# A change to a kernel

A Trainium2 kernel in raw Bass. Each change is traced through the code before it is run; then its result is given, and at the end why.

## The inputs

From the reference program:

~~~python
kernel_name = 'mk_gnn_resnorm_d1_gnn_r64_75a801'
~~~

The reference program's inputs, by name, type and shape:

~~~text
x: float32 [100000, 128]
src: int32 [125000]
dst: int32 [125000]
L0_gnn_w1a: float32 [128, 256]
L0_gnn_b1a: float32 [128]
L0_gnn_g1: float32 [128]
L0_gnn_be1: float32 [128]
L0_gnn_rm1: float32 [128]
L0_gnn_rv1: float32 [128]
L0_gnn_w1b: float32 [128, 128]
L0_gnn_b1b: float32 [128]
L0_gnn_w2a: float32 [128, 256]
L0_gnn_b2a: float32 [128]
L0_gnn_g2: float32 [128]
L0_gnn_be2: float32 [128]
L0_gnn_rm2: float32 [128]
L0_gnn_rv2: float32 [128]
L0_gnn_w2b: float32 [128, 128]
L0_gnn_b2b: float32 [128]
~~~

## The kernel

This version passes the check below. Parts that the changes do not touch are left out, as marked.

~~~python
from contextlib import ExitStack
import concourse.bass as bass
from concourse import mybir
ALU = mybir.AluOpType
ACT = mybir.ActivationFunctionType
F32 = mybir.dt.float32
BF16 = mybir.dt.bfloat16
F16 = mybir.dt.float16
F32R = mybir.dt.float32r
I32 = mybir.dt.int32
BN_EPS = 1e-5
LN_EPS = 1e-5
NORM_EPS = 1e-12
PN = 112
TILES = 3
SUB = PN * TILES
HALVES = 2
STEP = SUB * HALVES
SLOTS = 128
ROW = 125
WROWS = 5
WIN = ROW * WROWS
class Layer:
    def __init__(self, n, sems):
        self.n = n
        self.sems = sems
    def __getitem__(self, name):
        return self.sems[name]
def exists(i, back):
    return not isinstance(i, int) or i >= back
def gnn_kernel(nc, x, src, dst, weights, out):
    N, C = x.shape
    E = src.shape[0]
    ERWS = E // ROW
    STEPS = -(-N // STEP)
    NSUB = STEPS * HALVES
    SETS = -(-NSUB // 128)
    LAST = STEPS - 1
    assert E % ROW == 0 and C == 128 and STEPS % 2 == 1 and SUB + SLOTS + 1 <= WIN - ROW
    OVERLAP = STEPS * STEP - N
    assert OVERLAP % 2 == 0
    def node0(i):
        return N - STEP if isinstance(i, int) and i == LAST else i * STEP
    def rows_of(t, i):
        return t[bass.ds(node0(i), STEP), :].rearrange("(s p t) c -> p s (t c)", s=HALVES, t=TILES)
    acc_dram = nc.dram_tensor("acc_dram", (N, C), F32, kind="Internal").ap()
    P8, W8 = ERWS // 8, 8 * ROW
    assert N % P8 == 0
    h_dram = nc.dram_tensor("h_dram", (N, C), F32, kind="Internal").ap()
    src_rows = src.rearrange("(r e) -> r e", e=ROW)
    dst_rows = dst.rearrange("(r e) -> r e", e=ROW)
    with ExitStack() as ctx:
        def sb(name, shape, dt=F32):
            return ctx.enter_context(nc.sbuf_tensor(name, shape, dt))
        def sem(name):
            return ctx.enter_context(nc.semaphore(name))
        ident = sb("ident", [128, 128])
        ones_bf = sb("ones_bf", [128, 128], BF16)
        diff_iota = sb("diff_iota", [128, 128])
        node_iota = sb("node_iota", [128, TILES, PN], F16)
# ... lines 61 to 66 left out
        wb_t = sb("wb_t", [128, 2, C])
        wp = sb("wp", [128, 2, C])
        cols = sb("cols", [128, 2, 5])
        bn_s = sb("bn_s", [128, 2])
# ... lines 71 to 75 left out
        v_rest = sb("v_rest", [1, 2, 2, C])
        v_rows = sb("v_rows", [128, 2, C], BF16)
        row_first_i = sb("row_first_i", [128, 8], I32)
        row_first = sb("row_first", [128, 8])
# ... lines 80 to 92 left out
        packed = sb("packed", [128, SETS, WIN - 1], I32)
        found = sb("found", [128, SETS, 1 + SLOTS])
        found_i = sb("found_i", [128, 2, SETS, SLOTS], I32)
        found_f = sb("found_f", [128, 3, SETS, SLOTS])
        edge_idx = sb("edge_idx", [128, NSUB // 2, 4], I32)
        edge_loc = sb("edge_loc", [128, 128 * SETS])
# ... lines 99 to 101 left out
        loc_now = sb("loc_now", [128, 2, HALVES])
        gathered = sb("gathered", [128, 2, 4, C])
        x_part = sb("x_part", [128, 2, 2, STEP], F32R)
        g_t = sb("g_t", [128, 2, 4 * SLOTS])
        act_t = sb("act_t", [128, 2, STEP])
        msg_t = sb("msg_t", [128, 2, HALVES * SLOTS])
        msg_part = sb("msg_part", [128, 2, 3, HALVES * C], BF16)
        msg_rest = sb("msg_rest", [128, 2, HALVES * C])
# ... lines 110 to 134 left out
        before = sb("before", [128, 128])
# ... lines 136 to 152 left out
        ps_x = ctx.enter_context(nc.psum_tensor("ps_x", [128, HALVES, 512], F32))
        ps_u = ctx.enter_context(nc.psum_tensor("ps_u", [128, HALVES, 512], F32))
        ps_z = ctx.enter_context(nc.psum_tensor("ps_z", [128, HALVES, 512], F32))
        ps_g = ctx.enter_context(nc.psum_tensor("ps_g", [128, 512], F32))
        ps_e = ctx.enter_context(nc.psum_tensor("ps_e", [128, 512], F32))
# ... lines 158 to 178 left out
        def layer(n):
            L = Layer(n, {what: sem(f"{what}_{n}") for what in (
                    "idx_staged", "gathers_begun",
                    "xt_ps", "gt_ps", "u_ps", "pre_ps", "mout_ps", "z0_ps", "z1_ps",
                    "xl_made", "loc_made", "onehot_made", "mout_made",
                    "mrest_made", "mmid_made", "stats_made", "sums_begun", "sums_min", "var_made",
                    "root_inverted", "rinv_made", "z0_added", "z1_added",
                    "out_begun", "out_made",
                    "xh_made", "mh_made", "gt_made", "act_made", "msg_made", "z0_relued", "z1_relued", "root_made")})
            L.sems["x_loaded"] = [sem(f"x_loaded_{n}_{s}") for s in range(2)]
            L.sems["res_loaded"] = [sem(f"res_loaded_{n}_{s}") for s in range(2)]
            L.sems["rows_gathered"] = [sem(f"rows_gathered_{n}_{s}") for s in range(2)]
            L.sems["stored"] = [sem(f"stored_{n}_{s}") for s in range(2)]
            L.sems["z_read"] = (L["z0_relued"], L["z1_relued"]) if n == 0 else (L["z0_added"], L["z1_added"])
# ... lines 193 to 195 left out
        IN = (x, h_dram)
        OUT = (h_dram, out)
        def general_layer(n):
            return Layer(n, {what: sem(f"{what}_{n}") for what in (
                "g_cleared", "g_begun", "g_ended", "g_edges_loaded", "g_rows_gathered", "g_acc_gathered", "g_scattered",
                "g_turned", "g_turned_made", "g_pre", "g_msg_made", "g_mout", "g_mout_made", "g_sum",
                "g_sum_made", "g_dve", "g_acc_loaded", "g_node_dve", "g_sums_made", "g_root_made",
                "g_out_made", "g_stored")})
        general = [general_layer(0), general_layer(1)]
        def takes_general_path(eng):
            eng.wait_ge(layers[1]["stored"][0], loads(LAST))
            eng.wait_ge(layers[1]["stored"][1], loads(LAST - 1))
            eng.wait_ge(path_chosen, 1)
            return eng.value_load(general_i[0:1, 0:1], min_val=0, max_val=1)
        def loads(i):
            return (i // 2 + 1) * 16
        def slot_loads(i, slot):
            return loads(i) if isinstance(i, int) else (i - slot) * 8 + 16
        def over_steps(eng, step):
            step(0, 0)
            step(1, 1)
            with eng.Fori(2, LAST - 1, 2) as i:
                step(i, 0)
                step(i + 1, 1)
        def over_nodes(eng):
            with eng.Fori(0, LAST) as i:
                yield i
            yield LAST
        block = ctx.enter_context(nc.Block())
        @block.sync
        def _(sp):
            sp.dma_start(row_first_i[0:ERWS // 8, :],
                         dst.rearrange("(p c e) -> p c e", c=8, e=ROW)[:, :, 0],
                         allow_slow_non_contiguous=True).then_inc(first_loaded, 16)
            sp.wait_ge(next_cleared, 1)
            sp.dma_start(all_src_i[:], src.rearrange("(p w) -> p w", w=W8)).then_inc(all_loaded, 16)
            sp.dma_start(all_dst_i[:], dst.rearrange("(p w) -> p w", w=W8)).then_inc(all_loaded, 16)
            sp.dma_start(all_next_i[0:P8 - 1, :], dst[1:E - W8 + 1].rearrange("(p w) -> p w", w=W8)).then_inc(all_loaded, 16)
            sp.dma_start(all_next_i[P8 - 1:P8, 0:W8 - 1],
                         dst[E - W8 + 1:E].rearrange("(p w) -> p w", p=1)).then_inc(all_loaded, 16)
            for n, w in enumerate(weights):
                sp.dma_start(wa_raw[:, n, :], w["wa"]).then_inc(weights_loaded, 16)
                sp.dma_start(wb_raw[:, n, :], w["wb"]).then_inc(weights_loaded, 16)
                sp.dma_start(bb_row[0:1, n, :], w["bb"].rearrange("(a c) -> a c", a=1)).then_inc(weights_loaded, 16)
                for k, name in enumerate(("ba", "g", "be", "rm", "rv")):
                    sp.dma_start(cols[:, n, k:k + 1], w[name].rearrange("(c a) -> c a", a=1),
                                 allow_slow_non_contiguous=True).then_inc(weights_loaded, 16)
            sp.wait_ge(v_split, 1)
            for k in range(3):
                sp.dma_start(v_rows[k:k + 1, :, :], v_part[0:1, k, :, :]).then_inc(v_moved, 16)
            for L in layers:
                if L.n == 1:
                    sp.wait_ge(layers[0]["stored"][0], loads(LAST))
                    sp.wait_ge(layers[0]["stored"][1], loads(LAST - 1))
                def load(i, slot):
                    if exists(i, 2):
                        sp.wait_ge(L["xt_ps"], i - 1)
                    sp.dma_start(x_in[:, slot, :, :], rows_of(IN[L.n], i)).then_inc(L["x_loaded"][slot], 16)
                def load_residual(i, slot):
                    if exists(i, 2):
                        sp.wait_ge(L["z1_added"], i - 1)
                    sp.dma_start(res_in[:, slot, :, :], rows_of(x, i)).then_inc(L["res_loaded"][slot], 16)
                def store(i, slot):
                    sp.wait_ge(L["out_made"], i + 1)
                    if isinstance(i, int) and i == LAST:
                        sp.wait_ge(L["stored"][1], loads(LAST - 1))
                    sp.dma_start(rows_of(OUT[L.n], i),
                                 y_out[:, slot, :, :].rearrange("p (s t) c -> p s (t c)", s=HALVES)
                                 ).then_inc(L["stored"][slot], 16)
                def step(i, slot):
                    load(i, slot)
                    if L.n == 1 and exists(i, 1):
                        load_residual(i - 1, 1 - slot)
                    if exists(i, 4):
                        store(i - 4, slot)
                step(0, 0)
                step(1, 1)
                step(2, 0)
                step(3, 1)
                with sp.Fori(4, LAST - 1, 2) as i:
                    step(i, 0)
                    step(i + 1, 1)
                step(LAST, 0)
                store(LAST - 3, 1)
                if L.n == 1:
                    load_residual(LAST, 0)
                for i in (LAST - 2, LAST - 1, LAST):
                    store(i, i % 2)
            with sp.If(takes_general_path(sp)):
                for G in general:
                    if G.n == 1:
                        sp.wait_ge(general[0]["g_stored"], 16 * STEPS)
                    for i in over_nodes(sp):
                        sp.dma_start(rows_of(acc_dram, i), zeros[:]).then_inc(G["g_cleared"], 16)
                        sp.wait_ge(G["g_cleared"], i * 16 + 16)
                        sp.sem_inc(G["g_ended"], 1)
                    with sp.Fori(0, ERWS) as r:
                        def edges(t, p):
                            return t[bass.ds(r, 1), :].rearrange("r e -> e r" if p == 1 else "r e -> r e")
                        sp.dma_start(e_src_i[:], edges(src_rows, 1), allow_slow_non_contiguous=True
                                     ).then_inc(G["g_edges_loaded"], 16)
                        sp.dma_start(e_dst_i[:], edges(dst_rows, 1), allow_slow_non_contiguous=True
                                     ).then_inc(G["g_edges_loaded"], 16)
                        sp.dma_start(e_row_i[:], edges(dst_rows, 0).to_broadcast([ROW, ROW])
                                     ).then_inc(G["g_edges_loaded"], 16)
                        sp.wait_ge(G["g_scattered"], r * 16 + 16)
                        sp.sem_inc(G["g_ended"], 1)
                    for i in over_nodes(sp):
                        sp.dma_start(x_in[:, 0, :, :], rows_of(acc_dram, i)).then_inc(G["g_acc_loaded"], 16)
                        sp.dma_start(res_in[:, 0, :, :], rows_of(x, i)).then_inc(G["g_acc_loaded"], 16)
                        sp.wait_ge(G["g_out_made"], i + 1)
                        sp.dma_start(rows_of(OUT[G.n], i),
                                     y_out[:, 0, :, :].rearrange("p (s t) c -> p s (t c)", s=HALVES)
                                     ).then_inc(G["g_stored"], 16)
                        sp.wait_ge(G["g_stored"], i * 16 + 16)
                        sp.sem_inc(G["g_ended"], 1)
        @block.gpsimd
        def _(pool):
            nc.gpsimd.iota(diff_iota[:], [[1, 128]], base=0, channel_multiplier=-1,
                           allow_small_or_imprecise_dtypes=True)
            nc.gpsimd.iota(base_row[:], [[SUB, 128 * SETS]], base=0, channel_multiplier=0,
                           allow_small_or_imprecise_dtypes=True)
            for s in range(SETS):
                nc.gpsimd.iota(base_col[:, s:s + 1], [[0, 1]], base=SUB * 128 * s, channel_multiplier=SUB,
                               allow_small_or_imprecise_dtypes=True)
            nc.gpsimd.iota(node_iota[:], [[1, TILES], [TILES, PN]], base=0, channel_multiplier=0,
                           allow_small_or_imprecise_dtypes=True).then_inc(consts_made, 1)
            pool.wait_ge(consts_made, 1)
            nc.gpsimd.memset(node_iota[0:1, :, :], -1.0).then_inc(consts_made, 1)
            pool.wait_ge(win_idx_made, 1)
            for s in range(SETS):
                for r in range(WROWS):
                    for rows, win in ((src_rows, win_src_i), (dst_rows, win_dst_i)):
                        nc.gpsimd.indirect_dma_start(
                            out=win[:, s, r * ROW:(r + 1) * ROW], out_offset=None, in_=rows,
                            in_offset=bass.IndirectOffsetOnAxis(ap=win_idx[:, s, r:r + 1], axis=0),
                        ).then_inc(win_loaded[s], 16)
            pool.wait_ge(index_made, 3)
            for L in layers:
                if L.n == 1:
                    pool.wait_ge(layers[0]["stored"][0], loads(LAST))
                    pool.wait_ge(layers[0]["stored"][1], loads(LAST - 1))
                def gather(i, slot):
                    if exists(i, 2):
                        pool.wait_ge(L["rows_gathered"][slot], slot_loads(i, slot) * 4 - 64)
                    nc.gpsimd.tensor_copy(idx_now[:, slot, :], edge_idx[:, bass.ds(i, 1), :].rearrange(
                        "p i k -> p (i k)")).then_inc(L["idx_staged"], 1)
                    if exists(i, 2):
                        pool.wait_ge(L["gt_ps"], i - 1)
                    pool.wait_ge(L["idx_staged"], i + 1)
                    pool.sem_inc(L["gathers_begun"], 1)
                    for k in range(4):
                        nc.gpsimd.indirect_dma_start(
                            out=gathered[:, slot, k, :], out_offset=None, in_=IN[L.n],
                            in_offset=bass.IndirectOffsetOnAxis(ap=idx_now[:, slot, k:k + 1], axis=0),
                        ).then_inc(L["rows_gathered"][slot], 16)
                over_steps(pool, gather)
                gather(LAST, 0)
            with pool.If(takes_general_path(pool)):
                for G in general:
                    pool.wait_ge(G["g_cleared"], 16 * STEPS)
                    with pool.Fori(0, ERWS) as r:
                        pool.wait_ge(G["g_edges_loaded"], r * 48 + 48)
                        pool.sem_inc(G["g_begun"], 1)
                        for k, idx in enumerate((e_src_i, e_dst_i)):
                            nc.gpsimd.indirect_dma_start(
                                out=e_rows[:, k, :], out_offset=None, in_=IN[G.n],
                                in_offset=bass.IndirectOffsetOnAxis(ap=idx[:, 0:1], axis=0),
                            ).then_inc(G["g_rows_gathered"], 16)
                        nc.gpsimd.indirect_dma_start(
                            out=e_acc[:], out_offset=None, in_=acc_dram,
                            in_offset=bass.IndirectOffsetOnAxis(ap=e_dst_i[:, 0:1], axis=0),
                        ).then_inc(G["g_acc_gathered"], 16)
                        pool.wait_ge(G["g_sum_made"], r + 1)
                        pool.sem_inc(G["g_begun"], 1)
                        nc.gpsimd.indirect_dma_start(
                            out=acc_dram, out_offset=bass.IndirectOffsetOnAxis(ap=e_put_i[:, 0:1], axis=0),
                            in_=e_new[:], in_offset=None, bounds_check=N - 1, oob_is_err=False,
                        ).then_inc(G["g_scattered"], 16)
                        pool.wait_ge(G["g_scattered"], r * 16 + 16)
        @block.tensor
        def _(pe):
            pe.wait_ge(weights_loaded, 16 * 16)
            pe.wait_ge(dve_setup, 1)
            for n in range(2):
                for k, w in enumerate((wa_raw[:, n, 0:C], wa_raw[:, n, C:2 * C], wb_raw[:, n, :])):
                    last = nc.tensor.transpose(ps_x[:, n, k * C:(k + 1) * C], w, ident[:])
            last.then_inc(w_turned, 1)
            pe.wait_ge(rows_below, 1)
            for s in range(SETS):
                for c in range(8):
                    last = nc.tensor.matmul(ps_g[:, s:s + 1], below[0:ERWS // 8, c, s * 128:(s + 1) * 128],
                                            ones_bf[0:ERWS // 8, 0:1], start=(c == 0), stop=(c == 7))
            last.then_inc(rows_counted, 1)
            pe.wait_ge(v_made, 1)
            for n in range(2):
                last = nc.tensor.matmul(ps_u[0:1, n, 0:C], bn_t[:, n:n + 1], wb_t[:, n, :], start=True, stop=True)
            last.then_inc(v_made, 1)
            pe.wait_ge(found_made, 1)
            for k, ps in enumerate((ps_x[:, 0, :], ps_x[:, 1, :], ps_g)):
                for s in range(SETS):
                    last = nc.tensor.transpose(ps[:, s * 128:(s + 1) * 128], found_f[:, k, s, :], ident[:])
            last.then_inc(found_turned, 1)
            pe.wait_ge(faults_counted, 1)
            nc.tensor.matmul(ps_e[0:1, 0:2 + SETS], ones_f[:], faults[:], start=True, stop=True).then_inc(faults_summed, 1)
            pe.wait_ge(path_chosen, 1)
            pe.wait_ge(v_moved, 48)
            pe.wait_ge(index_made, 3)
            for L in layers:
                n = L.n
                def turn(i, slot):
                    pe.wait_ge(L["x_loaded"][slot], slot_loads(i, slot))
                    for s in range(HALVES):
                        for t in range(TILES):
                            last = nc.tensor.transpose(ps_x[:, s, t * PN:(t + 1) * PN],
                                                       x_in[:, slot, s, t * C:(t + 1) * C], ident[0:PN, 0:PN])
                    last.then_inc(L["xt_ps"], 1)
                    pe.wait_ge(L["rows_gathered"][slot], slot_loads(i, slot) * 4)
                    for k in range(4):
                        last = nc.tensor.transpose(ps_g[:, k * SLOTS:(k + 1) * SLOTS], gathered[:, slot, k, :], ident[:])
                    last.then_inc(L["gt_ps"], 1)
                def first_products(i, slot):
                    pe.wait_ge(L["gt_made"], i + 1)
                    pre = ps_e[:, 0:HALVES * SLOTS]
                    nc.tensor.matmul(pre, wr_t[:, n, :], g_t[:, slot, 0:2 * SLOTS], start=True, stop=False)
                    nc.tensor.matmul(pre, wd_t[:, n, :], g_t[:, slot, 2 * SLOTS:], start=False,
                                     stop=True).then_inc(L["pre_ps"], 1)
                    pe.wait_ge(L["xh_made"], i + 1)
                    pe.wait_ge(L["xl_made"], i + 1)
                    for w, k in ((0, 0), (0, 1), (1, 0)):
                        for s in range(HALVES):
                            last = nc.tensor.matmul(ps_u[:, s, 0:SUB], wl_part[:, n, w, :],
                                                    x_part[:, slot, k, s * SUB:(s + 1) * SUB],
                                                    start=(w + k == 0), stop=(w == 1))
                    last.then_inc(L["u_ps"], 1)
                def message_products(i, slot):
                    pe.wait_ge(L["msg_made"], i + 1)
                    for s in range(HALVES):
                        o = ps_e[:, (2 + s) * C:(3 + s) * C]
                        nc.tensor.matmul(o, msg_t[:, slot, s * SLOTS:(s + 1) * SLOTS], wp[:, n, :], start=True, stop=False)
                        last = nc.tensor.matmul(o, ones_bf[:], v_rows[:, n, :], start=False, stop=True)
                    last.then_inc(L["mout_ps"], 1)
                def node_products(i, slot, s):
                    if s == 0:
                        pe.wait_ge(L["act_made"], i + 1)
                        pe.wait_ge(L["onehot_made"], i + 1)
                        pe.wait_ge(L["mout_made"], i + 1)
                    if exists(i, 1):
                        pe.wait_ge(L["z_read"][s], i)
                    for t in range(TILES):
                        at = s * SUB + t * PN
                        nc.tensor.matmul(ps_z[0:PN, s, t * C:(t + 1) * C], act_t[:, slot, at:at + PN], wp[:, n, :],
                                         start=(t == 0), stop=False)
                    for t in range(TILES):
                        for k in range(3):
                            last = nc.tensor.matmul(ps_z[0:PN, s, t * C:(t + 1) * C],
                                                    onehot[:, slot, s, t * PN:(t + 1) * PN],
                                                    msg_part[:, slot, k, s * C:(s + 1) * C],
                                                    start=False, stop=(t == TILES - 1 and k == 2))
                    last.then_inc(L["z_ps"][s], 1)
                def step(i, slot):
                    turn(i + 1, 1 - slot)
                    node_products(i, slot, 0)
                    first_products(i + 1, 1 - slot)
                    message_products(i + 1, 1 - slot)
                    node_products(i, slot, 1)
                turn(0, 0)
                first_products(0, 0)
                message_products(0, 0)
                over_steps(pe, step)
                node_products(LAST, 0, 0)
                node_products(LAST, 0, 1)
            with pe.If(takes_general_path(pe)):
                for G in general:
                    n = G.n
                    with pe.Fori(0, ERWS) as r:
                        pe.wait_ge(G["g_rows_gathered"], r * 32 + 32)
                        for k in range(2):
                            last = nc.tensor.transpose(ps_g[:, k * 128:k * 128 + ROW], e_rows[:, k, :], ident[0:ROW, 0:ROW])
                        last.then_inc(G["g_turned"], 1)
                        pe.wait_ge(G["g_turned_made"], r + 1)
                        nc.tensor.matmul(ps_e[:, 0:ROW], wr_t[:, n, :], e_rows_t[:, 0, 0:ROW], start=True, stop=False)
                        nc.tensor.matmul(ps_e[:, 0:ROW], wd_t[:, n, :], e_rows_t[:, 1, 0:ROW], start=False,
                                         stop=True).then_inc(G["g_pre"], 1)
                        pe.wait_ge(G["g_msg_made"], r + 1)
                        nc.tensor.matmul(ps_u[0:ROW, 0, 0:C], e_msg_t[:, 0:ROW], wp[:, n, :], start=True, stop=False)
                        nc.tensor.matmul(ps_u[0:ROW, 0, 0:C], ones_bf[:, 0:ROW], v_rows[:, n, :], start=False,
                                         stop=True).then_inc(G["g_mout"], 1)
                        pe.wait_ge(G["g_mout_made"], r + 1)
                        nc.tensor.matmul(ps_z[0:ROW, 0, 0:C], e_same[:], e_out[:], start=True,
                                         stop=True).then_inc(G["g_sum"], 1)
        @block.scalar
        def _(act):
            act.wait_ge(act_setup, 1)
            nc.scalar.activation(bn_t[:], bn_u[:], ACT.Sqrt).then_inc(act_setup, 1)
            for L in layers:
                n = L.n
                bias = cols[:, n, 0:1]
                def turn(i, slot):
                    act.wait_ge(L["xt_ps"], i + 1)
                    nc.scalar.activation(x_part[:, slot, 0, :].rearrange("p (s c) -> p s c", s=HALVES),
                                         ps_x[:, :, 0:SUB], ACT.Copy).then_inc(L["xh_made"], 1)
                    act.wait_ge(L["gt_ps"], i + 1)
                    nc.scalar.activation(g_t[:, slot, :], ps_g[:], ACT.Copy).then_inc(L["gt_made"], 1)
                def relu_messages(i, slot):
                    act.wait_ge(L["pre_ps"], i + 1)
                    nc.scalar.activation(msg_t[:, slot, :].rearrange("p (s e) -> p s e", s=HALVES)[:, :, 1:],
                                         ps_e[:, 0:HALVES * SLOTS].rearrange("p (s e) -> p s e", s=HALVES)[:, :, 1:],
                                         ACT.Relu, bias=bias).then_inc(L["msg_made"], 1)
                def relu_nodes(i, slot):
                    act.wait_ge(L["mout_ps"], i + 1)
                    nc.scalar.activation(msg_part[:, slot, 0, :], ps_e[:, 2 * C:4 * C], ACT.Copy).then_inc(L["mh_made"], 1)
                    act.wait_ge(L["u_ps"], i + 1)
                    nc.scalar.activation(act_t[:, slot, :].rearrange("p (s c) -> p s c", s=HALVES), ps_u[:, :, 0:SUB],
                                         ACT.Relu, bias=bias).then_inc(L["act_made"], 1)
                def relu_out(i, slot, s):
                    act.wait_ge(L["z_ps"][s], i + 1)
                    if exists(i, 2) and s == 0:
                        act.wait_ge(L["out_made"], i - 1)
                    nc.scalar.activation(z_relu[:, slot, s * TILES:(s + 1) * TILES, :].rearrange("p t c -> p (t c)"),
                                         ps_z[0:PN, s, 0:TILES * C], ACT.Relu).then_inc(L["z_read"][s], 1)
                def root_of(i, slot):
                    act.wait_ge(L["sums_min"], i + 1)
                    nc.scalar.activation(root[:, slot, :], sumsq_min[:, slot, :], ACT.Sqrt).then_inc(L["root_made"], 1)
                def normalise(i, slot, s):
                    if s == 0:
                        act.wait_ge(L["rinv_made"], i + 1)
                        if exists(i, 2):
                            act.wait_ge(L["stored"][slot], slot_loads(i, slot) - 16)
                    for t in range(s * TILES, (s + 1) * TILES):
                        last = nc.scalar.activation(y_out[:, slot, t, :], y_sum[:, slot, t, :], ACT.Identity,
                                                    bias=shift[:, slot, t:t + 1], scale=rinv[:, slot, t:t + 1])
                    last.then_inc(L["out_begun" if s == 0 else "out_made"], 1)
                def step(i, slot):
                    turn(i + 1, 1 - slot)
                    if n == 0:
                        if exists(i, 1):
                            root_of(i - 1, 1 - slot)
                        relu_out(i, slot, 0)
                    elif exists(i, 2):
                        normalise(i - 2, slot, 1)
                    if n == 1 and exists(i, 1):
                        root_of(i - 1, 1 - slot)
                    relu_messages(i + 1, 1 - slot)
                    relu_nodes(i + 1, 1 - slot)
                    if n == 0:
                        relu_out(i, slot, 1)
                    elif exists(i, 1):
                        normalise(i - 1, 1 - slot, 0)
                turn(0, 0)
                relu_messages(0, 0)
                relu_nodes(0, 0)
                over_steps(act, step)
                if n == 0:
                    root_of(LAST - 1, 1)
                    relu_out(LAST, 0, 0)
                    relu_out(LAST, 0, 1)
                    root_of(LAST, 0)
                else:
                    normalise(LAST - 2, 0, 1)
                    root_of(LAST - 1, 1)
                    normalise(LAST - 1, 1, 0)
                    normalise(LAST - 1, 1, 1)
                    root_of(LAST, 0)
                    normalise(LAST, 0, 0)
                    normalise(LAST, 0, 1)
            with act.If(takes_general_path(act)):
                for G in general:
                    with act.Fori(0, ERWS) as r:
                        act.wait_ge(G["g_turned"], r + 1)
                        nc.scalar.activation(e_rows_t[:, :, 0:ROW], ps_g[:, 0:256].rearrange(
                            "p (k e) -> p k e", k=2)[:, :, 0:ROW], ACT.Copy).then_inc(G["g_turned_made"], 1)
                        act.wait_ge(G["g_pre"], r + 1)
                        nc.scalar.activation(e_msg_t[:, 0:ROW], ps_e[:, 0:ROW], ACT.Relu,
                                             bias=cols[:, G.n, 0:1]).then_inc(G["g_msg_made"], 1)
                    for i in over_nodes(act):
                        act.wait_ge(G["g_sums_made"], i + 1)
                        nc.scalar.activation(root[:, 0, :], sumsq_min[:, 0, :], ACT.Sqrt).then_inc(G["g_root_made"], 1)
        @block.vector
        def _(dve):
            done = [0]
            def link(ins):
                done[0] += 1
                ins.then_inc(dve_setup, 1)
                dve.wait_ge(dve_setup, done[0])
            V = nc.vector
            dve.wait_ge(consts_made, 2)
            V.memset(all_next_i[:], N).then_inc(next_cleared, 1)
            V.memset(ones_bf[:], 1.0)
            V.memset(ones_f[:], 1.0)
            V.memset(zeros[:], 0.0)
            V.memset(found[:, :, 0:1], 0.0)
            V.memset(msg_t[:], 0.0)
            V.memset(faults[:], 0.0)
            V.tensor_scalar(before[:], diff_iota[:], 0.0, None, ALU.is_lt)
            V.memset(v_rows[:], 0.0)
            link(V.tensor_scalar(ident[:], diff_iota[:], 0.0, None, ALU.is_equal))
            for v, gap in ((base_row, base_gap), (base_col, base_cgap)):
                link(V.tensor_scalar(gap[:], v[:], float(LAST * STEP), -float(OVERLAP), ALU.is_ge, ALU.mult))
                link(V.tensor_tensor(gap[:], gap[:], v[:], ALU.add))
                link(V.tensor_scalar(v[:], gap[:], float(N - SUB), None, ALU.min))
            dve.wait_ge(first_loaded, 16)
            q = ERWS // 8
            link(V.tensor_copy(row_first[0:q, :], row_first_i[0:q, :]))
            for c in range(8):
                last = V.tensor_scalar(below[0:q, c, :], base_row[0:q, :], row_first[0:q, c:c + 1], None, ALU.is_gt)
            last.then_inc(rows_below, 1)
            dve.wait_ge(rows_counted, 1)
            link(V.tensor_scalar(win_row[:], ps_g[:, 0:SETS], 1.0, 0.0, ALU.subtract, ALU.max))
            link(V.tensor_scalar(win_row[:], win_row[:], float(ERWS - WROWS), None, ALU.min))
            for r in range(WROWS):
                last = V.tensor_scalar(win_idx[:, :, r], win_row[:], float(r), None, ALU.add)
            last.then_inc(win_idx_made, 1)
            dve.wait_ge(all_loaded, 64)
            V.tensor_copy(all_src[:], all_src_i[:])
            V.tensor_copy(all_dst[:], all_dst_i[:])
            link(V.tensor_copy(all_next[:], all_next_i[:]))
            V.tensor_tensor(all_src[:], all_src[:], all_dst[:], ALU.is_equal)
            link(V.tensor_tensor(all_next[:], all_next[:], all_dst[:], ALU.subtract))
            link(V.tensor_scalar(all_dst[:], all_next[:], 0.0, None, ALU.is_gt))
            V.tensor_tensor_reduce(all_flag[:], all_src[:], all_dst[:], 1.0, 0.0, ALU.mult, ALU.add, faults[0:P8, 1:2])
            link(V.tensor_scalar(all_next[:], all_next[:], 0.0, None, ALU.is_lt))
            V.tensor_reduce(faults[0:P8, 0:1], all_next[:], mybir.AxisListType.X, ALU.add)
            link(V.tensor_scalar(faults[0:P8, 1:2], faults[0:P8, 1:2], float(N // P8), None, ALU.subtract))
            dve.wait_ge(weights_loaded, 16 * 16)
            V.tensor_scalar(bn_u[:], cols[:, :, 4], BN_EPS, None, ALU.add).then_inc(act_setup, 1)
            dve.wait_ge(w_turned, 1)
            for n in range(2):
                for k, w in enumerate((wl_t, wr_t, wb_t)):
                    last = V.tensor_copy(w[:, n, :], ps_x[:, n, k * C:(k + 1) * C])
            link(last)
            link(V.tensor_copy(wl_part[:, :, 0, :], wl_t[:]))
            V.tensor_tensor(wl_part[:, :, 1, :], wl_t[:], wl_part[:, :, 0, :].bitcast(F32), ALU.subtract)
            dve.wait_ge(act_setup, 2)
            link(V.reciprocal(bn_u[:], bn_t[:]))
            link(V.tensor_tensor(bn_s[:], bn_u[:], cols[:, :, 1], ALU.mult))
            link(V.tensor_tensor(bn_u[:], bn_s[:], cols[:, :, 3], ALU.mult))
            V.tensor_tensor(bn_t[:], cols[:, :, 2], bn_u[:], ALU.subtract).then_inc(v_made, 1)
            for n in range(2):
                V.tensor_tensor(wd_t[:, n, :], wl_t[:, n, :], wr_t[:, n, :], ALU.subtract)
                V.tensor_scalar(wp[:, n, :], wb_t[:, n, :], bn_s[:, n:n + 1], None, ALU.mult)
            dve.wait_ge(v_made, 2)
            link(V.tensor_tensor(v_row[:], ps_u[0:1, :, 0:C], bb_row[:], ALU.add))
            link(V.tensor_copy(v_part[0:1, 0], v_row[:]))
            link(V.tensor_tensor(v_rest[0:1, 0], v_row[:], v_part[0:1, 0], ALU.subtract))
            link(V.tensor_copy(v_part[0:1, 1], v_rest[0:1, 0]))
            link(V.tensor_tensor(v_rest[0:1, 1], v_rest[0:1, 0], v_part[0:1, 1], ALU.subtract))
            V.tensor_copy(v_part[0:1, 2], v_rest[0:1, 1]).then_inc(v_split, 1)
            M = WIN - 1
            for s in range(SETS):
                dve.wait_ge(win_loaded[s], 2 * WROWS * 16)
                V.tensor_copy(win_src[:, s, :], win_src_i[:, s, :])
                link(V.tensor_copy(win_dst[:, s, :], win_dst_i[:, s, :]))
                link(V.tensor_tensor(win_a[:, s, 0:M], win_dst[:, s, 0:M], win_dst[:, s, 1:], ALU.not_equal))
                link(V.tensor_tensor(win_b[:, s, 0:M], win_dst[:, s, 0:M], win_src[:, s, 0:M], ALU.is_equal))
                link(V.tensor_tensor(win_b[:, s, 0:M], win_a[:, s, 0:M], win_b[:, s, 0:M], ALU.mult))
                link(V.tensor_scalar(win_a[:, s, 0:M], win_b[:, s, 0:M], -1.0, 1.0, ALU.mult, ALU.add))
                link(V.tensor_scalar(win_dst[:, s, 0:M], win_dst[:, s, 0:M], base_col[:, s:s + 1], None, ALU.subtract))
                link(V.scalar_tensor_tensor(win_b[:, s, 0:M], win_dst[:, s, 0:M], 0.0, win_a[:, s, 0:M],
                                            ALU.is_ge, ALU.mult))
                link(V.scalar_tensor_tensor(win_a[:, s, 0:M], win_dst[:, s, 0:M], float(SUB), win_b[:, s, 0:M],
                                            ALU.is_lt, ALU.mult))
                V.scalar_tensor_tensor(win_dst_i[:, s, 0:M], win_dst[:, s, 0:M], 2049.0, win_a[:, s, 0:M],
                                       ALU.add, ALU.mult)
                link(V.tensor_tensor(win_src_i[:, s, 0:M], win_src[:, s, 0:M], win_a[:, s, 0:M], ALU.mult))
                link(V.scalar_tensor_tensor(packed[:, s, :], win_dst_i[:, s, 0:M], 17, win_src_i[:, s, 0:M],
                                            ALU.logical_shift_left, ALU.bitwise_or))
            start = done[0]
            for r in range(SLOTS // 8):
                for s in range(SETS):
                    if r:
                        dve.wait_ge(dve_setup, start + (2 * r - 1) * SETS + s + 1)
                    V.max(found[:, s, 8 * r + 1:8 * r + 9], packed[:, s, :].bitcast(F32)).then_inc(dve_setup, 1)
                for s in range(SETS):
                    dve.wait_ge(dve_setup, start + 2 * r * SETS + s + 1)
                    V.match_replace(packed[:, s, :].bitcast(F32), found[:, s, 8 * r + 1:8 * r + 9],
                                    packed[:, s, :].bitcast(F32), 0.0).then_inc(dve_setup, 1)
            done[0] = start + 2 * SETS * SLOTS // 8
            dve.wait_ge(dve_setup, done[0])
            for s in range(SETS):
                last = V.tensor_reduce(faults[:, 2 + s:3 + s], packed[:, s, :].bitcast(F32), mybir.AxisListType.X, ALU.max)
            link(last)
            V.tensor_tensor(faults[:, 2:], faults[:, 2:], found[:, :, SLOTS], ALU.max)
            bits = found[:, :, 0:SLOTS].bitcast(I32)
            V.tensor_scalar(found_i[:, 0], bits, (1 << 17) - 1, None, ALU.bitwise_and)
            link(V.tensor_scalar(found_i[:, 1], bits, 17, 2047, ALU.logical_shift_right, ALU.bitwise_and))
# ... lines 682 to 689 left out
            V.tensor_copy(edge_idx[:, :, 0:2], ps_x[:, 0, 0:NSUB].rearrange("p (i h) -> p i h", h=2)).then_inc(index_made, 1)
            V.tensor_copy(edge_idx[:, :, 2:4], ps_g[:, 0:NSUB].rearrange("p (i h) -> p i h", h=2)).then_inc(index_made, 1)
            V.tensor_copy(edge_loc[:, 0:NSUB], ps_x[:, 1, 0:NSUB]).then_inc(index_made, 1)
            dve.wait_ge(index_made, 3)
            dve.wait_ge(faults_summed, 1)
            link(V.tensor_copy(faults_sum[:], ps_e[0:1, 0:2 + SETS]))
            link(V.tensor_tensor(faults_sum[:], faults_sum[:], faults_sum[:], ALU.mult))
            link(V.tensor_reduce(faults_all[:], faults_sum[:], mybir.AxisListType.X, ALU.max))
            V.tensor_scalar(general_i[:], faults_all[:], 1.0, None, ALU.min).then_inc(path_chosen, 1)
            dve.wait_ge(path_chosen, 1)
            for L in layers:
                n = L.n
                def mark(i, slot):
                    if exists(i, 2):
                        dve.wait_ge(L["z1_ps"], i - 1)
                    V.tensor_copy(loc_now[:, slot, :], edge_loc[:, bass.ds(i * 2, 2)]).then_inc(L["loc_made"], 1)
                    dve.wait_ge(L["loc_made"], i + 1)
                    for h in range(HALVES):
                        last = V.tensor_scalar(onehot[:, slot, h, :], node_iota[:].rearrange("p t q -> p (t q)"),
                                               loc_now[:, slot, h:h + 1], None, ALU.is_equal)
                    last.then_inc(L["onehot_made"], 1)
                def turn(i, slot):
                    dve.wait_ge(L["xh_made"], i + 1)
                    V.tensor_tensor(x_part[:, slot, 1, :].rearrange("p (s c) -> p s c", s=HALVES), ps_x[:, :, 0:SUB],
                                    x_part[:, slot, 0, :].bitcast(F32).rearrange("p (s c) -> p s c", s=HALVES),
                                    ALU.subtract).then_inc(L["xl_made"], 1)
                def messages(i, slot):
                    dve.wait_ge(L["mh_made"], i + 1)
                    V.tensor_tensor(msg_rest[:, slot, :], ps_e[:, 2 * C:4 * C], msg_part[:, slot, 0, :],
                                    ALU.subtract).then_inc(L["mrest_made"], 1)
                    dve.wait_ge(L["mrest_made"], i + 1)
                    V.tensor_copy(msg_part[:, slot, 1, :], msg_rest[:, slot, :]).then_inc(L["mmid_made"], 1)
                    dve.wait_ge(L["mmid_made"], i + 1)
                    V.tensor_tensor(msg_part[:, slot, 2, :], msg_rest[:, slot, :], msg_part[:, slot, 1, :],
                                    ALU.subtract).then_inc(L["mout_made"], 1)
                def square_sums(i, slot, s):
                    dve.wait_ge(L["z_read"][s], i + 1)
                    for t in range(s * TILES, (s + 1) * TILES):
                        last = V.tensor_tensor_reduce(squares[:, slot, t, :], z_relu[:, slot, t, :], z_relu[:, slot, t, :],
                                                      1.0, 0.0, ALU.mult, ALU.add, sumsq[:, slot, t:t + 1])
                    if s == 1:
                        last.then_inc(L["stats_made"], 1)
                def floor(i, slot):
                    dve.wait_ge(L["stats_made"], i + 1)
                    V.tensor_scalar(sumsq_min[:, slot, :], sumsq[:, slot, :], NORM_EPS ** 2, None,
                                    ALU.max).then_inc(L["sums_min"], 1)
                def residual(i, slot, s):
                    dve.wait_ge(L["z_ps"][s], i + 1)
                    if s == 0:
                        dve.wait_ge(L["res_loaded"][slot], slot_loads(i, slot))
                    if exists(i, 2):
                        dve.wait_ge(L["out_begun" if s == 0 else "out_made"], i - 1)
# ... lines 742 to 748 left out
                def variances(i, slot):
                    dve.wait_ge(L["stats_made"], i + 1)
                    dve.sem_inc(L["sums_begun"], 1)
                    for t in range(HALVES * TILES):
                        last = V.bn_aggr(meanvar[:, slot, t, :], stats[:, slot, t, :])
                    last.then_inc(L["var_made"], 1)
                    dve.wait_ge(L["var_made"], i + 1)
                    V.tensor_scalar(sumsq_min[:, slot, :], meanvar[:, slot, :, 1], LN_EPS, None,
                                    ALU.add).then_inc(L["sums_min"], 1)
                def inverse_root(i, slot):
                    dve.wait_ge(L["root_made"], i + 1)
                    V.reciprocal(rinv[:, slot, :], root[:, slot, :]).then_inc(L["root_inverted"], 1)
                def normalise(i, slot):
                    if exists(i, 2):
                        dve.wait_ge(L["stored"][slot], slot_loads(i, slot) - 16)
                    dve.wait_ge(L["root_inverted"], i + 1)
                    V.tensor_tensor(y_out[:, slot, :, :], z_relu[:, slot, :, :],
                                    rinv[:, slot, :].unsqueeze(2).to_broadcast([PN, HALVES * TILES, C]),
                                    ALU.mult).then_inc(L["out_made"], 1)
                def shift_of(i, slot):
                    dve.wait_ge(L["root_inverted"], i + 1)
                    V.scalar_tensor_tensor(shift[:, slot, :], meanvar[:, slot, :, 0], -1.0, rinv[:, slot, :],
                                           ALU.mult, ALU.mult).then_inc(L["rinv_made"], 1)
# ... lines 772 to 821 left out
            with dve.If(takes_general_path(dve)):
                for G in general:
# ... lines 824 to 826 left out
                        def link_edge(ins):
                            at[0] += 1
                            ins.then_inc(G["g_dve"], 1)
                            dve.wait_ge(G["g_dve"], r * 7 + at[0])
# ... lines 831 to 843 left out
                    T = HALVES * TILES
# ... lines 845 to 847 left out
                        def link_node(ins):
                            at[0] += 1
                            ins.then_inc(G["g_node_dve"], 1)
                            dve.wait_ge(G["g_node_dve"], i * (3 + n) + at[0])
# ... lines 852 to 883 left out
_W = ("wa", "ba", "g", "be", "rm", "rv", "wb", "bb")
_NAMES = [{"wa": f"L0_gnn_w{n}a", "ba": f"L0_gnn_b{n}a", "g": f"L0_gnn_g{n}", "be": f"L0_gnn_be{n}",
           "rm": f"L0_gnn_rm{n}", "rv": f"L0_gnn_rv{n}", "wb": f"L0_gnn_w{n}b", "bb": f"L0_gnn_b{n}b"} for n in (1, 2)]
_INS = ["x", "src", "dst"] + [d[k] for d in _NAMES for k in _W]
def kernel(**inputs):
# ... lines 889 to 891 left out
    from concourse.bass_utils import run_bass_kernel_spmd as _run
    nc = _bacc.Bacc("TRN2", target_bir_lowering=False, num_devices=1)
    arrays, aps = {}, {}
    for name in _INS:
        a = _np.ascontiguousarray(inputs[name])
        arrays[f"in_{name}_dram"] = a
        aps[name] = nc.dram_tensor(f"in_{name}_dram", a.shape, _mybir.dt.from_np(a.dtype), kind="ExternalInput").ap()
    out = nc.dram_tensor("out_dram", inputs["x"].shape, _mybir.dt.float32, kind="ExternalOutput").ap()
# ... lines 900 to 903 left out
~~~

## The check

Each version is built for the chip and then run in the instruction-level simulator with its race detector on. The run must end, and the outputs must be finite and agree with the reference within bounds. A version can fail by a data race, a semaphore race, a deadlock, NaN or inf, wrong values, a read of memory that it has not written, or a refusal by the build. The simulator fills memory that was never written with NaN and refuses most reads of bytes that still belong to an earlier tile. The race detector takes semaphore waits and drains, with what follows from them, as order. Queue order serves between TensorE's matmuls and transposes, except in the row-tile case below; on another engine it does not order a compute instruction's write after an earlier compute instruction's read, whatever the distance. It also counts as data races, when nothing orders them, two engines on one PSUM bank and 32-partition quadrant, reads included; two matmuls from different row tiles of one tiling mode into one bank and quadrant; and two Pool instructions in which different Q7 cores both read or both write the same 16 partitions, the cores being counted from each operand's start partition. A wait on an engine's compute instruction covers its earlier compute instructions. Most reads of SBUF or PSUM bytes last written under another tensor's name are refused, padding included.

## Change 1, to the kernel above

~~~diff
--- before.py
+++ after.py
@@ -404,16 +404,16 @@
             for L in layers:
                 n = L.n
                 def turn(i, slot):
+                    pe.wait_ge(L["rows_gathered"][slot], slot_loads(i, slot) * 4)
+                    for k in range(4):
+                        last = nc.tensor.transpose(ps_g[:, k * SLOTS:(k + 1) * SLOTS], gathered[:, slot, k, :], ident[:])
+                    last.then_inc(L["gt_ps"], 1)
                     pe.wait_ge(L["x_loaded"][slot], slot_loads(i, slot))
                     for s in range(HALVES):
                         for t in range(TILES):
                             last = nc.tensor.transpose(ps_x[:, s, t * PN:(t + 1) * PN],
                                                        x_in[:, slot, s, t * C:(t + 1) * C], ident[0:PN, 0:PN])
                     last.then_inc(L["xt_ps"], 1)
-                    pe.wait_ge(L["rows_gathered"][slot], slot_loads(i, slot) * 4)
-                    for k in range(4):
-                        last = nc.tensor.transpose(ps_g[:, k * SLOTS:(k + 1) * SLOTS], gathered[:, slot, k, :], ident[:])
-                    last.then_inc(L["gt_ps"], 1)
                 def first_products(i, slot):
                     pe.wait_ge(L["gt_made"], i + 1)
                     pre = ps_e[:, 0:HALVES * SLOTS]
@@ -430,10 +430,11 @@
                     last.then_inc(L["u_ps"], 1)
                 def message_products(i, slot):
                     pe.wait_ge(L["msg_made"], i + 1)
+                    nc.tensor.matmul(ps_e[:, 2 * C:4 * C].rearrange("p (s c) -> p s c", s=HALVES), ones_bf[:],
+                                     v_rows[:, n:n + 1, :].to_broadcast([128, HALVES, C]), start=True, stop=False)
                     for s in range(HALVES):
-                        o = ps_e[:, (2 + s) * C:(3 + s) * C]
-                        nc.tensor.matmul(o, msg_t[:, slot, s * SLOTS:(s + 1) * SLOTS], wp[:, n, :], start=True, stop=False)
-                        last = nc.tensor.matmul(o, ones_bf[:], v_rows[:, n, :], start=False, stop=True)
+                        last = nc.tensor.matmul(ps_e[:, (2 + s) * C:(3 + s) * C], msg_t[:, slot, s * SLOTS:(s + 1) * SLOTS],
+                                                wp[:, n, :], start=False, stop=(s == HALVES - 1))
                     last.then_inc(L["mout_ps"], 1)
                 def node_products(i, slot, s):
                     if s == 0:
@@ -492,11 +493,11 @@
                 n = L.n
                 bias = cols[:, n, 0:1]
                 def turn(i, slot):
+                    act.wait_ge(L["gt_ps"], i + 1)
+                    nc.scalar.activation(g_t[:, slot, :], ps_g[:], ACT.Copy).then_inc(L["gt_made"], 1)
                     act.wait_ge(L["xt_ps"], i + 1)
                     nc.scalar.activation(x_part[:, slot, 0, :].rearrange("p (s c) -> p s c", s=HALVES),
                                          ps_x[:, :, 0:SUB], ACT.Copy).then_inc(L["xh_made"], 1)
-                    act.wait_ge(L["gt_ps"], i + 1)
-                    nc.scalar.activation(g_t[:, slot, :], ps_g[:], ACT.Copy).then_inc(L["gt_made"], 1)
                 def relu_messages(i, slot):
                     act.wait_ge(L["pre_ps"], i + 1)
                     nc.scalar.activation(msg_t[:, slot, :].rearrange("p (s e) -> p s e", s=HALVES)[:, :, 1:],
~~~

### Trace

1. Hunks.
- Hunk 1: PE `turn` now waits on `rows_gathered` and transposes into `ps_g` (`gt_ps`) first, then waits on `x_loaded` and transposes into `ps_x` (`xt_ps`).
- Hunk 2: `message_products` writes the bias once, one matmul over `ps_e[:, 256:512]` with a broadcast `v_rows` operand and `start=True`, then two `msg_t` matmuls with `start=False`.
- Hunk 3: ACT `turn` copies `ps_g` to `g_t` (`gt_made`) first, then `ps_x` to `x_part[:, slot, 0]` (`xh_made`).

2. Reuse of `ps_g` and `ps_x` on PE. `turn(1)` writes `ps_g`, last read by ACT `turn(0)`; `first_products(0)` already waited `gt_made >= 1`. It writes `ps_x`, read by ACT and DVE for step 0; `first_products(0)` waited `xh_made >= 1` and `xl_made >= 1`. The same holds for step i+1 up to `turn(LAST)`. The first `turn(0)` follows `index_made >= 3`, covering the setup reads of `ps_g` and `ps_x`. ACT's overwrite of `g_t[:, slot]` follows `gt_ps`, issued behind the earlier `pre` matmuls on PE. Closed.

3. Deadlock. Pool `gather(i)` waits `gt_ps >= i - 1` and SP `load(i)` waits `xt_ps >= i - 1`; both come from PE `turn(i-2)`, whose own waits are only on gather and load i-2, behind PE's waits of earlier steps. ACT's waits now follow PE's new order. No cycle appears.

4. Accumulation in hunk 2. `ps_e` is 512 fp32, one bank. The `start=True` matmul writes 128 partitions, columns 256–511. The Trainium skill, page "PSUM — Partial Sum Buffer", states that a first matmul clears the written-bits of the whole bank on the quadrants it writes, not the data, and sets those of its own columns. The two following matmuls find columns 256–383 and 384–511 set and add. The `pre` group in columns 0–255 is finished and read, by `pe.wait_ge(L["msg_made"], i + 1)`. Output is 256 columns, under 512; both operands are BF16; `v_rows` was memset and loaded before `v_moved >= 48`. On a zero-step moving operand for the builder, the Trainium skill does not say. The sum is the same up to order.

5. What the old order gave `first_products`. Its `pre` matmuls write `ps_e[:, 0:256]` after one wait, `pe.wait_ge(L["gt_made"], i + 1)`; the waits on `xh_made` and `xl_made` come after them. DVE `messages(i)` reads the same bank: `V.tensor_tensor(msg_rest[:, slot, :], ps_e[:, 2 * C:4 * C], ...)`, all four quadrants. Is that read ordered before `pre` of step i+1? PE `step(i)` runs `turn(i+1)`, `node_products(i, slot, 0)`, then `first_products(i+1)`. `node_products` with s = 0 waits `mout_made >= i + 1`, the last instruction of `messages(i)`. For i = 0, `mout_made >= 1` precedes `pre` of step 1. ACT's read in `relu_nodes(i)` is covered by `act_made >= i + 1`. Closed, and this also covers the bias matmul onto columns 256–511.

6. Banks of `ps_x`. ACT reads `ps_x[:, :, 0:SUB]`, then DVE `turn` reads it after `xh_made >= i + 1`. ACT's next read needs `xt_ps >= i + 2`, behind PE's `xl_made` wait. The two engines never meet there.

7. `x_part[:, slot, 0]` overwrite by ACT at step i+2. Readers: PE `first_products(i)` and DVE `turn(i)`. `xt_ps >= i + 3` comes from a PE instruction behind both. Ordered.

8. Waits that lean on `gt_made` implying `xh_made`. Before, `gt_made` followed `xh_made` on ACT; now it precedes it. Only `pre` runs between those waits, and it reads `wr_t`, `wd_t`, `g_t`, none written by the `x_part` copy. Waits leaning on `gt_ps` implying the `ps_x` transposes: Pool overwrites `gathered[:, slot]` only, read by the transposes that raise `gt_ps`. SP overwrites `x_in[:, slot]` after `xt_ps`, exact.

9. Semaphore races on DMA counters. `gather(i)` waits `rows_gathered[slot] >= slot_loads * 4 - 64`; for i = 2 that is 128 − 64 = 64, and then `gt_ps >= 1`, which follows PE's own wait of 64. `load(2)` waits `xt_ps >= 1`, following PE's `x_loaded[0] >= 16`. Increments stay behind the waits.

10. Layer boundary. Layer 1's `turn(0)` starts with `rows_gathered`, gathered after both `stored` waits of layer 0, so layer 0's PSUM readers are done. `x_in` reload waits likewise on SP.

11. The DVE `step` and `residual` lines are left out and are not guessed at; the printed waits close each point without them.

12. Weighing. No race, deadlock or wrong value follows from the printed lines. The riskiest new access is the broadcast bias matmul into `ps_e[:, 256:512]`: its order is closed by `msg_made >= i + 1` and the earlier `mout_made` wait, its accumulation by step 4. The remaining doubt is builder acceptance of the broadcast operand and the single `stop` across two sub-ranges. The forecast is a pass.

Verdict before the run: it passes the check (chance of passing: 80 in 100).

### Result

The version passed the check.

## Why change 1 passed

A near version failed with a data race:

~~~text
PsumBankConflict: PSUM bank conflict (core 0): Activation READ(ps_e) and the earlier PE WRITE(ps_e) both use PSUM bank 7, partitions 0-31, and nothing orders them: the earlier instruction is PE instruction #61 and engine Activation is only synchronized with PE instructions through #54.
Prior Instruction I-891 :  PE Matmult out=[dt.float32@ps_e_set+256:[[512, 128], [1, 256]]] in=[dt.bfloat16@v_rows_set:[[256, 128], [0, 2], [1, 128]], dt.bfloat16@ones_bf_set:[[128, 128], [1, 128]]] start_tensor_calc=True stop_tensor_calc=False tile_size=(128, 128) tile_position=(0, 0) 
[cut]
~~~

From that version to this one:

~~~diff
--- before.py
+++ after.py
@@ -430,7 +430,7 @@
                     last.then_inc(L["u_ps"], 1)
                 def message_products(i, slot):
+                    pe.wait_ge(L["msg_made"], i + 1)
                     nc.tensor.matmul(ps_e[:, 2 * C:4 * C].rearrange("p (s c) -> p s c", s=HALVES), ones_bf[:],
                                      v_rows[:, n:n + 1, :].to_broadcast([128, HALVES, C]), start=True, stop=False)
-                    pe.wait_ge(L["msg_made"], i + 1)
                     for s in range(HALVES):
                         last = nc.tensor.matmul(ps_e[:, (2 + s) * C:(3 + s) * C], msg_t[:, slot, s * SLOTS:(s + 1) * SLOTS],
~~~

The exposed place is bank 7, which holds all 512 fp32 columns of `ps_e`. ScalarE's `relu_messages` reads columns 0–255 after `pre_ps`, and the new bias matmul writes columns 256–511 on all 128 partitions. The matmul needs no data from `msg_t`, so it looks free to issue early. The deciding rule comes from the message and from the Trainium skill, page "PSUM — Partial Sum Buffer": two engines on one bank and quadrant collide even at disjoint columns, so the guard goes by bank, not by address.

The line that keeps it right is `pe.wait_ge(L["msg_made"], i + 1)` at the head of `message_products`, since `msg_made` is raised by that ScalarE read. The near version placed the wait after the bias matmul. I-891 is that matmul: `ps_e_set+256`, 256 columns, the zero-step `v_rows_set` operand. The Activation read is `relu_messages`, which waits only on `pre_ps`: `relu_nodes` reads `ps_e` only after `mout_ps`, which covers the bias matmul, and the six `ps_u` matmuls of `first_products` fill the gap between PE #54, which raises `pre_ps`, and #61. The kernel before the change had the same wait ahead of its first write to `ps_e[:, 256:]`.

Accumulation holds as well: the `start=True` matmul covers both 128-column halves, so each `start=False` matmul adds. Behaviour on a chip is not run.

The trace in hindsight. Steps 4 and 12 decided it by naming `msg_made >= i + 1` as the order for the bias matmul, though step 4 argued it from the written-bits and did not state the bank collision with the ScalarE read. Step 10 rested partly on left-out lines, the DVE lines that issue the chain up to `out_made` and so tie layer 0's PSUM readers to `stored`; PE's own printed waits on `gt_made`, `xh_made`, `xl_made` and `mout_made` for step `LAST` already cover the readers of `ps_g`, `ps_x` and `ps_e`. The result settles step 12's doubts for the build and the simulator: the zero-step moving operand and the single `stop` over two sub-ranges are accepted.

To carry over. When a matmul is added or moved earlier into a PSUM bank that another engine reads, check that it sits behind the wait on that engine's read, even if the columns are disjoint and the matmul needs none of the data read.
